# A change to a kernel

A Trainium2 kernel in raw Bass. Each change is traced through the code before it is run; then its result is given, and at the end why.

## The inputs

From the reference program:

~~~python
kernel_name = 'mk_prb_d2_jaxref_r8_9d6a14'
~~~

The reference program's inputs, by name, type and shape:

~~~text
L0_attn_x: float32 [32, 256, 128]
L0_attn_rby: float32 [3]
L0_attn_Wq: float32 [128, 128]
L0_attn_bq: float32 [128]
L0_attn_Wk: float32 [128, 128]
L0_attn_bk: float32 [128]
L0_attn_Wv: float32 [128, 128]
L0_attn_bv: float32 [128]
L0_attn_Wo: float32 [128, 128]
L0_attn_bo: float32 [128]
L0_attn_ln_gamma: float32 [128]
L0_attn_ln_beta: float32 [128]
L0_ffn_Wg: float32 [128, 8]
L0_ffn_W1: float32 [8, 128, 256]
L0_ffn_W2: float32 [8, 256, 128]
L1_attn_qkv_w: float32 [384, 128]
L1_attn_qkv_b: float32 [384]
L1_attn_proj_w: float32 [128, 128]
L1_attn_proj_b: float32 [128]
L1_attn_projection_matrix: float32 [64, 8]
L1_ffn_router_W: float32 [2, 128, 6]
L1_ffn_router_b: float32 [2, 6]
L1_ffn_gate_bias: float32 [2, 6]
L1_ffn_exp_Wup: float32 [6, 128, 128]
L1_ffn_exp_bup: float32 [6, 128]
L1_ffn_exp_Wg: float32 [6, 128, 128]
L1_ffn_exp_bg: float32 [6, 128]
L1_ffn_exp_Wdown: float32 [6, 128, 128]
L1_ffn_exp_bdown: float32 [6, 128]
L1_ffn_share_Wup: float32 [128, 256]
L1_ffn_share_bup: float32 [256]
L1_ffn_share_Wg: float32 [128, 128]
L1_ffn_share_bg: float32 [128]
L1_ffn_share_Wdown: float32 [128, 128]
L1_ffn_share_bdown: float32 [128]
L1_ffn_norm_w: float32 [2, 128]
~~~

## The kernel

This version passes the check below. Parts that the changes do not touch are left out, as marked.

~~~python
import math
from contextlib import ExitStack
import concourse.bass as bass
from concourse import mybir
F32 = mybir.dt.float32
F32R = mybir.dt.float32r
I32 = mybir.dt.int32
ALU = mybir.AluOpType
ACT = mybir.ActivationFunctionType
AX = mybir.AxisListType
P = 128
SEQ = 256
# ... lines 13 to 16 left out
HEADS, HD = 16, 8
# ... lines 18 to 21 left out
BASE = 32
# ... lines 23 to 54 left out
    def __init__(self, eng, sem, base=0):
        self.eng, self.sem, self.base, self.n = eng, sem, base, 0
# ... lines 57 to 66 left out
def carry_wait(core, eng):
    eng.sem_inc(core.passed, 1)
# ... lines 69 to 84 left out
def norm_block(nc, core, x_dram, pack_dram):
    with ExitStack() as ctx:
        sb = lambda name, shape, dt=F32: ctx.enter_context(nc.sbuf_tensor(name, shape, dt))
        sem = lambda name: based(nc, ctx, name)
# ... lines 89 to 108 left out
        def _(sp):
# ... lines 110 to 115 left out
            with sp.Fori(0, TILES // CHUNK // 2 - 1) as i:
                for par in range(2):
                    sp.wait_ge(x_in[par], 16 * i + 16 + BASE)
                    carry_wait(core, sp)
# ... lines 120 to 124 left out
        def _(pool):
            pool.memset(core.minus_half[:, :], -0.5).then_inc(half, 1)
            pool.wait_ge(half, 1 + BASE)
            def inverse_std(c):
                pool.wait_ge(mv_ready, CHUNK * c.n + CHUNK + BASE)
                pool.wait_ge(xn_ready, CHUNK * c.n - CHUNK + BASE)
                carry_wait(core, pool)
# ... lines 132 to 135 left out
                carry_wait(core, pool)
# ... lines 137 to 140 left out
        def _(dve):
            def moments(c):
# ... lines 143 to 147 left out
                carry_wait(core, dve)
# ... lines 149 to 161 left out
        def _(act):
            def move(c):
                act.wait_ge(logits_done, c.n - 1 + BASE)
                for g in range(HALVES):
                    act.wait_ge(turned, HALVES * c.n + g + 1 + BASE)
                    act.activation(xnt[:, c.par, g], ps_t[g][:, :], ACT.Copy).then_inc(xnt_ready, 1)
                    act.activation(core.xnt[:, bass.ds((c.n * HALVES + g) * (GROUP * P), GROUP * P)], ps_t[g][:, :],
                                   ACT.Copy).then_inc(moved, 1)
            def keep(c):
                act.wait_ge(logits_done, c.n + 1 + BASE)
                act.activation(core.probs[:, tiles_of(c), :], ps_l[c.par][:, 0:CHUNK * E0].rearrange("p (t e) -> p t e", e=E0),
                               ACT.Copy).then_inc(logits_kept, 1)
# ... lines 174 to 202 left out
        sem = lambda name: based(nc, ctx, name)
# ... lines 204 to 344 left out
def attention_block(nc, core):
    with ExitStack() as ctx:
        sb = lambda name, shape, dt=F32: ctx.enter_context(nc.sbuf_tensor(name, shape, dt))
        sem = lambda name: based(nc, ctx, name)
# ... lines 349 to 412 left out
        def _(pool):
# ... lines 414 to 438 left out
            def start(q):
                pool.wait_ge(projected, 8 * q.n - 8 + BASE)
                pool.wait_ge(v_made, 2 * q.n - 2 + BASE)
                carry_wait(core, pool)
                pool.tensor_tensor(xpt[:, q.par], core.xnt[:, bass.ds(q.n * SEQ, SEQ)], pe_t[:, :],
                                   ALU.add).then_inc(xpt_ready, 1)
            def upper_half(p, s):
                pool.wait_ge(full_ready, 8 * p.n + s + 1 + BASE)
                pool.wait_ge(split, 8 * p.n + s - 1 + BASE)
                carry_wait(core, pool)
                pool.tensor_copy(upper[:, s % 2], full[:, s % 2]).then_inc(upper_ready, 1)
            def residual(t):
                pool.wait_ge(y_ready, t.n + BASE)
                carry_wait(core, pool)
# ... lines 453 to 459 left out
            def inverse_std(t):
                pool.wait_ge(mv_ready, 2 * t.n + 2 + BASE)
                carry_wait(core, pool)
# ... lines 463 to 465 left out
            def finish(t):
# ... lines 467 to 471 left out
                carry_wait(core, pool)
# ... lines 473 to 488 left out
        def _(sp):
            sp.wait_ge(dve_set, 1 + BASE)
            with sp.Fori(0, BATCH // 2) as i:
                for par in range(2):
                    n = 2 * i + par
                    for pair in range(2):
                        two = slice(2 * pair, 2 * pair + 2)
                        sp.wait_ge(split, 8 * n + 2 * pair + 2 + BASE)
                        carry_wait(core, sp)
                        sp.wait_ge(scored, 8 * n - 12 + 4 * pair + BASE)
                        carry_wait(core, sp)
# ... lines 500 to 505 left out
        def _(dve):
# ... lines 507 to 560 left out
            def sum_y(b):
# ... lines 562 to 569 left out
                carry_wait(core, dve)
# ... lines 571 to 602 left out
        def _(act):
# ... lines 604 to 606 left out
            def biased(p, s, place):
# ... lines 608 to 610 left out
                act.activation(full[:, s % 2], ps_a[place % 2][:, 0:SEQ], ACT.Identity,
                               bias=(bk if isk else bq)[:, g:g + 1], scale=1.0 if isk else factor).then_inc(full_ready, 1)
# ... lines 613 to 616 left out
            def move_o(b, half):
                act.wait_ge(av_done, 8 * b.n + 4 * half + 4 + BASE)
                act.wait_ge(o_turned, 2 * b.n + BASE)
                act.activation(ot[:, 2 * half:2 * half + 2], ps_o[half][:, :].rearrange("p (g q) -> p g q", g=2),
                               ACT.Copy).then_inc(ot_ready, 1)
            def move_at(t):
                act.wait_ge(at_turned, t.n + 1 + BASE)
                act.activation(att[:, :, :].rearrange("p t d -> p (t d)"), ps_o[1][:, 0:256], ACT.Copy).then_inc(att_ready, 1)
# ... lines 625 to 749 left out
def expert_block(nc, core):
    with ExitStack() as ctx:
        sb = lambda name, shape, dt=F32: ctx.enter_context(nc.sbuf_tensor(name, shape, dt))
        sem = lambda name: based(nc, ctx, name)
        pb = lambda name, cols: ctx.enter_context(nc.psum_tensor(name, [P, cols], F32))
        N = GROUP * P
# ... lines 756 to 761 left out
        gate = sb("e_gate", [P, 2, GROUP, E0])
        ps_h = [pb(f"e_ps_h{u}", 512) for u in range(4)]
        ps_y = [pb(f"e_ps_y{u}", 512) for u in range(2)]
        gate_ready, h_made, h_ready, y_made = sem("e_gate_ready"), sem("e_h_made"), sem("e_h_ready"), sem("e_y_made")
# ... lines 766 to 774 left out
        def _(pool):
            with pool.Fori(0, ROUNDS) as i:
                for u in range(2):
# ... lines 778 to 780 left out
                    carry_wait(core, pool)
                    pool.tensor_copy(x_hi[:, u], group).then_inc(x_hi_ready, 1)
                    pool.wait_ge(x_hi_ready, n + 1 + BASE)
                    carry_wait(core, pool)
                    pool.tensor_tensor(x_lo[:, u], group, x_hi[:, u].bitcast(F32), ALU.subtract).then_inc(x_lo_ready, 1)
        @block.tensor
        def _(pe):
            def hidden(n, n_side, e):
                pe.wait_ge(x_lo_ready, n + 1 + BASE)
                for f in range(2):
                    pe.wait_ge(h_ready, (16 * n + 2 * e + f - 3 if e >= 2 else 16 * n) + BASE)
                    product(pe, ps_h[2 * (e % 2) + f][:, :], (w1_hi[:, e, f, :], w1_lo[:, e, f, :]),
                            (x_hi[:, n_side], x_lo[:, n_side])).then_inc(h_made, 1)
            def output(n, e):
                pe.wait_ge(h_ready, 16 * n + 2 * e + 2 + BASE)
# ... lines 796 to 811 left out
        def _(act):
            with act.Fori(0, ROUNDS) as i:
                for u in range(2):
                    n = 2 * i + u
                    for e in range(E0):
                        for f in range(2):
                            act.wait_ge(h_made, 16 * n + 2 * e + f + 1 + BASE)
                            act.wait_ge(y_made, (8 * n + e - 1 if e >= 2 else 8 * n) + BASE)
                            act.activation(hid[:, e % 2, f, :], ps_h[2 * (e % 2) + f][:, :], ACT.Gelu).then_inc(h_ready, 1)
        @block.vector
        def _(dve):
# ... lines 823 to 827 left out
            with dve.Fori(0, ROUNDS) as i:
                for u in range(2):
                    n = 2 * i + u
                    dve.tensor_copy(gate[:, u], core.gates[:, bass.ds(n * GROUP, GROUP), :]).then_inc(gate_ready, 1)
                    dve.wait_ge(gate_ready, n + 1 + BASE)
                    for e in range(E0):
                        dve.wait_ge(y_made, 8 * n + e + 1 + BASE)
                        for t in range(GROUP):
                            ps, out, g = ps_y[e % 2][:, t * P:(t + 1) * P], acc[:, u, t, :], gate[:, u, t, e:e + 1]
# ... lines 837 to 845 left out
def second_block(nc, core, out_dram):
    with ExitStack() as ctx:
        sb = lambda name, shape, dt=F32: ctx.enter_context(nc.sbuf_tensor(name, shape, dt))
        sem = lambda name: based(nc, ctx, name)
        pb = lambda name, cols: ctx.enter_context(nc.psum_tensor(name, [P, cols], F32))
        N = GROUP * P
# ... lines 852 to 854 left out
        EPS = 1e-6
# ... lines 856 to 861 left out
        x_hi = sb("s_x_hi", [P, 2, CYCLES, N], F32R)
# ... lines 863 to 865 left out
        gate_hi = sb("s_gate_hi", [P, STEPS, P], F32R)
        gate_lo = sb("s_gate_lo", [P, STEPS, P], F32R)
        gate_b = sb("s_gate_b", [P, STEPS])
        half_b = sb("s_half_b", [P, STEPS])
        h = sb("s_h", [P, 4, N])
        th = sb("s_th", [P, 2, N])
        h2 = sb("s_h2", [P, 2, N])
        acc = sb("s_acc", [P, 2, GROUP, P])
        down = sb("s_down", [P, STEPS - 1, P])
        msq = sb("s_msq", [P, GROUP])
        rms = sb("s_rms", [P, GROUP])
        sq = sb("s_sq", [P, P])
        g = sb("s_g", [P, GROUP, E1])
        gb = sb("s_gb", [P, GROUP, E1])
        eq = sb("s_eq", [P, GROUP, E1])
        first = sb("s_first", [P, GROUP, E1])
        second = sb("s_second", [P, GROUP, E1])
        top = sb("s_top", [P, GROUP])
        w = sb("s_w", [P, 2, GROUP, 8])
        wt = sb("s_wt", [8, N])
        wp_hi = sb("s_wp_hi", [P, 2, HEADS * M], F32R)
        wp_lo = sb("s_wp_lo", [P, 2, HEADS * M], F32R)
        bp = sb("s_bp", [2, 2, HEADS * M], F32R)
        bp_hi = sb("s_bp_hi", [2, HEADS * M], F32R)
        one_f = sb("s_one_f", [2, P])
        ones = sb("s_ones", [2, P], F32R)
        v = sb("s_v", [P, 2, 2, C, 32])
        fmax = sb("s_fmax", [P, 2, HEADS])
        feat = sb("s_feat", [P, 4, HEADS * M])
        qpt = sb("s_qpt", [P, C, 2, P])
        kvt = sb("s_kvt", [P, 2, P])
        kv = sb("s_kv", [P, C, 32])
        ot = sb("s_ot", [P, 2, 2, P])
        den = sb("s_den", [P, 2, HEADS])
        rec = sb("s_rec", [P, 2, HEADS])
        at = sb("s_at", [P, 2, P])
        att = sb("s_att", [P, 2, P])
        res = sb("s_res", [P, 2, GROUP, P])
        ps_c = pb("s_ps_c", 1024)
        ps_m = pb("s_ps_m", 512)
        ps_u = pb("s_ps_u", 512)
        ps_g = [pb(f"s_ps_g{u}", 512) for u in range(2)]
        ps_d = pb("s_ps_d", 512)
        ps_n = pb("s_ps_n", 512)
        set_pool, set_pe, set_dve, set_act = sem("s_set_pool"), sem("s_set_pe"), sem("s_set_dve"), sem("s_set_act")
        st_ready, mv_ready, ve_ready, rstd_ready = sem("s_st_ready"), sem("s_mv_ready"), sem("s_ve_ready"), sem("s_rstd_ready")
        xn_ready, cur_ready = sem("s_xn_ready"), sem("s_cur_ready")
        c_made, c_read = sem("s_c_made"), sem("s_c_read")
        up_made, h_ready, gate_made, th_ready = sem("s_up_made"), sem("s_h_ready"), sem("s_gate_made"), sem("s_th_ready")
        th_own, h2_ready, down_made, acc_step = sem("s_th_own"), sem("s_h2_ready"), sem("s_down_made"), sem("s_acc_step")
        p_ready = [sem("s_p_ready_even"), sem("s_p_ready_odd")]
        route, tanh_in, tanh_out, w_ready = sem("s_route"), sem("s_tanh_in"), sem("s_tanh_out"), sem("s_w_ready")
        z_made, msq_ready, rms_own, rms_ready = sem("s_z_made"), sem("s_msq_ready"), sem("s_rms_own"), sem("s_rms_ready")
        v_ready, f_own, exped, k_ready = sem("s_v_ready"), sem("s_f_own"), sem("s_exped"), sem("s_k_ready")
        o_own = sem("s_o_own")
        hi_ready, lo_ready = sem("s_hi_ready"), sem("s_lo_ready")
        res_ready, fin_done, written = sem("s_res_ready"), sem("s_fin_done"), sem("s_written")
        JOBS = ("TURN", "GATE", "V", "WT", "KVT", "KV", "OT", "O", "AT", "OUT")
        TURN, GATE, V, WT, KVT, KV, OT, O, AT, OUT = range(len(JOBS))
        made = [sem(f"s_made_{name}") for name in JOBS]
        read = [sem(f"s_read_{name}") for name in JOBS]
        nc.all_engine_barrier()
        block = ctx.enter_context(nc.Block())
        ident = field(core, "ident")
        GROUPS = TILES // GROUP
        TAIL = 5
        CJ = 6
        K0, Q0, K1, TQ0, Q1, TQ1 = range(CJ)
        FEATURES = [(K0, 0, 0), (Q0, 1, 0), (K1, 0, 1), (Q1, 1, 1)]
        tiles = lambda t: slice(t * P, (t + 1) * P)
        weights = lambda name: field(core, name).rearrange("p (e n) -> p e n", n=P)
        up_w, gw_w = weights("up"), weights("gw")
        def step(x):
            if x < NS:
                return (weights("s_up")[:, x, :], field(core, "s_up_b")[:, x:x + 1], field(core, "s_gw"),
                        field(core, "s_gw_b"), E1)
            e = x - NS
            return up_w[:, e, :], field(core, "up_b")[:, e:e + 1], gw_w[:, e, :], field(core, "gw_b")[:, e:e + 1], e
        class Run:
            def __init__(self, i, j):
                self.b, self.j = 4 * i + j, j
                self.side, self.cyc = j % 2, j // 2
                self.group = 2 * i + self.side
        def over_runs(eng, head, slot):
            def window(run, nxt, then):
                for k in range(TAIL, STEPS):
                    slot(k, None, run, nxt)
                for k in range(TAIL):
                    slot(k, run, nxt, then)
            start = Run(0, 0)
            head(start)
            for k in range(TAIL):
                slot(k, None, start, Run(0, 1))
            with eng.Fori(0, GROUPS // 2 - 1) as i:
                for j in range(4):
                    window(Run(i, j), *[Run(i, m) if m < 4 else Run(i + 1, m - 4) for m in (j + 1, j + 2)])
            end = GROUPS // 2 - 1
            for j in range(4):
                window(Run(end, j), *[Run(end, m) if m < 4 else None for m in (j + 1, j + 2)])
        def behind(k, lag, prev, run):
            return (run, k - lag) if k >= lag else (prev, k - lag + STEPS)
        @block.gpsimd
        def _(pool):
            c = Chain(pool, set_pool)
            c.step(pool.tensor_scalar(down[:, 0:E1, :], weights("down"), 0.5, None, ALU.mult))
            c.step(pool.tensor_scalar(down[:, E1, :], field(core, "s_down"), 0.5, None, ALU.mult))
            c.link(pool.memset(v[:, :, :, :, :], 0.0))
            c.step(pool.memset(v[:, :, :, :, HD:HD + 1], 1.0))
            c.step(pool.memset(v[:, :, :, :, 2 * HD + 1:2 * HD + 2], 1.0))
            c.link(pool.memset(w[:, :, :, :], 0.0))
            c.step(pool.memset(w[:, :, :, E1:E1 + 1], float(NS)))
            c.link(pool.memset(one_f[:, :], 1.0))
            c.link(pool.tensor_copy(ones[:, :], one_f[:, :]))
            def silu(r, x):
                pool.wait_ge(h_ready, 8 * r.b + x + 1 + BASE)
                pool.wait_ge(th_ready, 8 * r.b + x + 1 + BASE)
                carry_wait(core, pool)
                pool.tensor_scalar(th[:, x % 2], th[:, x % 2], 1.0, None, ALU.add).then_inc(th_own, 1)
                pool.wait_ge(th_own, 4 * r.b + x // 2 + 1 + BASE)
                pool.tensor_tensor(th[:, x % 2], th[:, x % 2], h[:, x % 4], ALU.mult).then_inc(p_ready[1], 1)
            def inverse_std(r):
                pool.wait_ge(mv_ready, 4 * r.group + 4 + BASE)
                carry_wait(core, pool)
                pool.tensor_scalar(ve[:, :], mv[:, :, 1], 1e-5, None, ALU.add).then_inc(ve_ready, 1)
                pool.wait_ge(ve_ready, r.group + 1 + BASE)
                pool.tensor_tensor(rstd[:, :], ve[:, :], core.minus_half[:, 0:GROUP], ALU.pow).then_inc(rstd_ready, 1)
            def halve(r):
                pool.wait_ge(read[TURN], r.b + 1 + BASE)
                carry_wait(core, pool)
                pool.tensor_copy(x_hi[:, r.side, r.cyc], curt[:, r.side, r.cyc]).then_inc(hi_ready, 1)
                pool.wait_ge(hi_ready, r.b + 1 + BASE)
                pool.tensor_tensor(x_lo[:, r.side, r.cyc], curt[:, r.side, r.cyc], x_hi[:, r.side, r.cyc].bitcast(F32),
                                   ALU.subtract).then_inc(lo_ready, 1)
            def head(r):
                inverse_std(r)
                halve(r)
            def slot(k, prev, run, nxt):
                r, x = behind(k, 1, prev, run)
                if r and x % 2:
                    silu(r, x)
                if k == 5 and nxt:
                    halve(nxt)
                if k == 1 and nxt and nxt.cyc == 0:
                    inverse_std(nxt)
                if k == 2 and prev:
                    pool.wait_ge(msq_ready, 4 * prev.b + 4 + BASE)
                    carry_wait(core, pool)
                    pool.tensor_scalar(msq[:, :], msq[:, :], 1.0 / P, EPS, ALU.mult, ALU.add).then_inc(rms_own, 1)
                    pool.wait_ge(rms_own, prev.b + 1 + BASE)
                    pool.tensor_tensor(rms[:, :], msq[:, :], core.minus_half[:, 0:GROUP], ALU.pow).then_inc(rms_ready, 1)
                if k == 4 and prev and prev.cyc == 1:
                    pool.wait_ge(cur_ready, 4 * prev.b + 4 + BASE)
                    pool.wait_ge(read[OUT], prev.b + 1 + BASE)
                    pool.tensor_tensor(res[:, prev.side], res[:, prev.side], cur[:, prev.side, CYCLES],
                                       ALU.add).then_inc(fin_done, 1)
                if k == 7 and run.cyc == 0:
                    pool.wait_ge(written, 16 * run.group - 16 + BASE)
                    carry_wait(core, pool)
                    pool.tensor_tensor(res[:, run.side], core.x[:, bass.ds(run.group * GROUP, GROUP), :],
                                       field(core, "pb").unsqueeze(1).broadcast_to([P, GROUP, P]),
                                       ALU.add).then_inc(res_ready, 1)
            over_runs(pool, head, slot)
        @block.sync
        def _(sp):
            out = out_dram.rearrange("(t p) d -> p t d", p=P)
            with sp.Fori(0, GROUPS // 2) as i:
                for side in range(2):
                    sp.wait_ge(fin_done, 2 * i + side + 1 + BASE)
                    carry_wait(core, sp)
                    sp.dma_start(out[:, bass.ds((2 * i + side) * GROUP, GROUP), :], res[:, side]).then_inc(written, 16)
                    sp.wait_ge(written, 16 * (2 * i + side) + 16 + BASE)
                    carry_wait(core, sp)
            sp.wait_ge(written, 16 * GROUPS + BASE)
        @block.vector
        def _(dve):
            scale = 1.0 / math.sqrt(HD)
            c = Chain(dve, set_dve)
            for i in range(2):
                dve.wait_ge(set_pe, 2 * i + 1 + BASE)
                c.link(dve.tensor_scalar(wp_hi[:, i, :], ps_c[:, :], scale, None, ALU.mult))
                c.link(dve.scalar_tensor_tensor(wp_lo[:, i, :], ps_c[:, :], scale, wp_hi[:, i, :].bitcast(F32),
                                                ALU.mult, ALU.subtract))
                dve.wait_ge(set_pe, 2 * i + 2 + BASE)
                c.link(dve.tensor_scalar(bp_hi[:, :], ps_c[0:2, :], scale, None, ALU.mult))
                lo = qpt[0:2, :, :, :].rearrange("p a b c -> p (a b c)")[:, 0:HEADS * M]
                c.link(dve.tensor_scalar(lo, ps_c[0:2, :], scale, None, ALU.mult))
                c.link(dve.scalar_tensor_tensor(bp[:, i, :], bp_hi[:, :].bitcast(F32),
                                                field(core, "bias_lo")[0:2, :], lo, ALU.mult, ALU.add))
            dve.wait_ge(set_pe, 5 + BASE)
            c.link(dve.tensor_copy(feat[:, 0, :], ps_c[:, :]))
            dve.wait_ge(set_pe, 6 + BASE)
            gates = ps_c[:, :].rearrange("p (x n) -> p x n", n=P)
            c.link(dve.tensor_copy(gate_hi[:, :, :], gates))
            c.link(dve.tensor_tensor(gate_lo[:, :, :], gates, gate_hi[:, :, :].bitcast(F32), ALU.subtract))
            c.link(dve.tensor_tensor(gate_b[:, NS:STEPS], ps_m[:, NS:STEPS], field(core, "gw_b"), ALU.add))
            c.link(dve.tensor_scalar(gate_b[:, 0:NS], ps_m[:, 0:NS], field(core, "s_gw_b"), None, ALU.add))
            c.link(dve.tensor_scalar(half_b[:, :], gate_b[:, :], 0.5, None, ALU.mult))
            for to, x in ((slice(0, NS), weights("s_up")), (slice(NS, STEPS), up_w)):
                c.link(dve.tensor_copy(up_hi[:, to, :], x))
                c.link(dve.tensor_tensor(up_lo[:, to, :], x, up_hi[:, to, :].bitcast(F32), ALU.subtract))
            dve.wait_ge(set_pool, 9 + BASE)
            def best(own, out):
                rev = field(core, "rev_expert")[:, 0:E1].unsqueeze(1).broadcast_to([P, GROUP, E1])
                over_top = top[:, :].unsqueeze(2).broadcast_to([P, GROUP, E1])
                own.link(dve.tensor_reduce(top[:, :], gb[:, :, :], AX.X, ALU.max))
                own.link(dve.tensor_tensor(eq[:, :, :], gb[:, :, :], over_top, ALU.is_equal))
                own.link(dve.tensor_tensor(eq[:, :, :], eq[:, :, :], rev, ALU.mult))
                own.link(dve.tensor_reduce(top[:, :], eq[:, :, :], AX.X, ALU.max))
                own.link(dve.tensor_tensor(out, eq[:, :, :], over_top, ALU.is_equal))
            def logits(r):
                wide = field(core, "router_b")[:, r.cyc * E1:(r.cyc + 1) * E1].unsqueeze(1).broadcast_to([P, GROUP, E1])
                dve.wait_ge(made[GATE], r.b + 1 + BASE)
                dve.tensor_tensor(g[:, :, :], ps_m[:, 0:GROUP * E1].rearrange("p (t e) -> p t e", e=E1), wide,
                                  ALU.add).then_inc(read[GATE], 1)
            def router(r):
                own = Chain(dve, route, 15 * r.b)
                wide = field(core, "gate_b")[:, r.cyc * E1:(r.cyc + 1) * E1].unsqueeze(1).broadcast_to([P, GROUP, E1])
                dve.wait_ge(read[GATE], r.b + 1 + BASE)
                own.link(dve.tensor_tensor(gb[:, :, :], g[:, :, :], wide, ALU.add))
                best(own, first[:, :, :])
                own.link(dve.scalar_tensor_tensor(gb[:, :, :], first[:, :, :], -3e38, gb[:, :, :], ALU.mult, ALU.add))
                best(own, second[:, :, :])
                own.link(dve.tensor_tensor(eq[:, :, :], first[:, :, :], second[:, :, :], ALU.subtract))
                own.link(dve.tensor_tensor(gb[:, :, :], g[:, :, :], eq[:, :, :], ALU.mult))
                dve.tensor_reduce(top[:, :], gb[:, :, :], AX.X, ALU.add).then_inc(tanh_in, 1)
            def routed(r):
                own = Chain(dve, route, 15 * r.b + 14)
                dve.wait_ge(tanh_out, r.b + 1 + BASE)
                own.link(dve.tensor_tensor(eq[:, :, :], eq[:, :, :], top[:, :].unsqueeze(2).broadcast_to([P, GROUP, E1]), ALU.mult))
                dve.tensor_tensor(gb[:, :, :], first[:, :, :], second[:, :, :], ALU.add).then_inc(w_ready, 1)
                dve.wait_ge(w_ready, 3 * r.b + 1 + BASE)
                dve.tensor_tensor(gb[:, :, :], gb[:, :, :], eq[:, :, :], ALU.add).then_inc(w_ready, 1)
                dve.wait_ge(w_ready, 3 * r.b + 2 + BASE)
                dve.wait_ge(made[WT], r.b + BASE)
                dve.tensor_scalar(w[:, r.side, :, 0:E1], gb[:, :, :], 0.5, None, ALU.mult).then_inc(w_ready, 1)
            def silu(r, x):
                if x % 2 == 0:
                    dve.wait_ge(h_ready, 8 * r.b + x + 1 + BASE)
                    dve.wait_ge(th_ready, 8 * r.b + x + 1 + BASE)
                    dve.scalar_tensor_tensor(th[:, x % 2], th[:, x % 2], 1.0, h[:, x % 4], ALU.add,
                                             ALU.mult).then_inc(p_ready[0], 1)
                dve.wait_ge(p_ready[x % 2], 4 * r.b + x // 2 + 1 + BASE)
                dve.wait_ge(down_made, 8 * r.b + x - 1 + BASE)
                dve.scalar_tensor_tensor(h2[:, x % 2], ps_g[x % 2][:, :], gate_b[:, x:x + 1], th[:, x % 2],
                                         ALU.add, ALU.mult).then_inc(h2_ready, 1)
            def gather(r, x):
                if x == NS - 1:
                    dve.wait_ge(z_made, r.b + 1 + BASE)
                    for t in range(GROUP):
                        dve.tensor_tensor(acc[:, r.side, t, :], cur[:, r.side, r.cyc, t, :], ps_d[:, tiles(t)],
                                          ALU.add).then_inc(acc_step, 1)
                    return
                e = x - NS
                dve.wait_ge(down_made, 8 * r.b + x + 1 + BASE)
                dve.wait_ge(w_ready, 3 * r.b + 3 + BASE)
                for t in range(GROUP):
                    dve.wait_ge(acc_step, SUMS * r.b + 4 * e + 1 + t + BASE)
                    dve.scalar_tensor_tensor(acc[:, r.side, t, :], ps_d[:, tiles(t)], w[:, r.side, t, e:e + 1], acc[:, r.side, t, :],
                                             ALU.mult, ALU.add).then_inc(acc_step, 1)
            def rms_norm(r):
                dve.wait_ge(rms_ready, r.b + 1 + BASE)
                for t in range(GROUP):
                    dve.scalar_tensor_tensor(cur[:, r.side, r.cyc + 1, t, :], acc[:, r.side, t, :], rms[:, t:t + 1],
                                             weights("norm_w")[:, r.cyc, :], ALU.mult, ALU.mult).then_inc(cur_ready, 1)
            def feature(r, i):
                job, _, _ = FEATURES[i]
                ps = ps_c[:, :].rearrange("p (h m) -> p h m", m=M)
                dve.wait_ge(c_made, CJ * r.b + job + 1 + BASE)
                dve.tensor_reduce(fmax[:, i % 2, :], ps, AX.X, ALU.max).then_inc(f_own, 1)
                dve.wait_ge(f_own, 4 * r.b + i + 1 + BASE)
                dve.tensor_tensor(feat[:, i].rearrange("p (h m) -> p h m", m=M), ps,
                                  fmax[:, i % 2, :].unsqueeze(2).broadcast_to([P, HEADS, M]), ALU.subtract).then_inc(c_read, 1)
            def values(r):
                dve.wait_ge(made[V], r.b + 1 + BASE)
                for t in range(2):
                    ins = dve.tensor_tensor(v[:, r.side, t, :, 0:2 * HD + 2].rearrange("p c (a r) -> p c a r", a=2)[:, :, :, 0:HD],
                                            ps_m[:, tiles(t)].rearrange("p (c a r) -> p c a r", c=C, a=2),
                                            field(core, "vb").rearrange("p (c a r) -> p c a r", c=C, a=2), ALU.add)
                    ins.then_inc(v_ready if t == 0 else read[V], 1)
            def kv_mask(r):
                dve.wait_ge(made[KV], r.b + 1 + BASE)
                dve.tensor_tensor(kv[:, :, :].rearrange("p c r -> p (c r)"), ps_n[:, 0:256], field(core, "kv_mask"),
                                  ALU.mult).then_inc(read[KV], 1)
            def normalise(r):
                ps = ps_m[:, :].rearrange("p (t c r) -> p t c r", t=2, c=C)
                own = Chain(dve, o_own, 4 * r.b)
                dve.wait_ge(made[O], r.b + 1 + BASE)
                for t in range(2):
                    dens = ps[:, t, :, 0:18].rearrange("p c (a r) -> p c a r", a=2)[:, :, :, HD]
                    own.step(dve.tensor_scalar(den[:, t, :].rearrange("p (c a) -> p c a", a=2), dens, 64 * EPS, None, ALU.add))
                dve.wait_ge(o_own, 4 * r.b + 2 + BASE)
                own.link(dve.reciprocal(rec[:, :, :], den[:, :, :]))
                for t in range(2):
                    dve.tensor_tensor(at[:, t].rearrange("p (c a r) -> p c a r", c=C, a=2),
                                      ps[:, t, :, 0:18].rearrange("p c (a r) -> p c a r", a=2)[:, :, :, 0:HD],
                                      rec[:, t, :].rearrange("p (c a) -> p c a", a=2).unsqueeze(3).broadcast_to([P, C, 2, HD]),
                                      ALU.mult).then_inc(o_own if t == 0 else read[O], 1)
            def finish(r):
                dve.wait_ge(made[OUT], r.b + 1 + BASE)
                dve.wait_ge(res_ready, r.group + 1 + BASE)
                two = slice(2 * r.cyc, 2 * r.cyc + 2)
                dve.tensor_tensor(res[:, r.side, two, :], ps_n[:, 0:256].rearrange("p (t d) -> p t d", t=2),
                                  res[:, r.side, two, :], ALU.add).then_inc(read[OUT], 1)
            def moments(r):
                for t in range(GROUP):
                    dve.bn_stats(stats[:, t, :], core.x[:, r.group * GROUP + t, :]).then_inc(st_ready, 1)
                dve.wait_ge(st_ready, 4 * r.group + 4 + BASE)
                carry_wait(core, dve)
                for t in range(GROUP):
                    dve.bn_aggr(mv[:, t, :], stats[:, t, :]).then_inc(mv_ready, 1)
            def norm(r):
                dve.wait_ge(rstd_ready, r.group + 1 + BASE)
                for t in range(GROUP):
                    dve.tensor_scalar(cur[:, r.side, 0, t, :], core.x[:, r.group * GROUP + t, :], mv[:, t, 0:1],
                                      rstd[:, t:t + 1], ALU.subtract, ALU.mult).then_inc(xn_ready, 1)
            def head(r):
                moments(r)
                norm(r)
                values(r)
                logits(r)
                router(r)
            def slot(k, prev, run, nxt):
                r, x = behind(k, 1, prev, run)
                if r:
                    silu(r, x)
                if k == 0 and run:
                    routed(run)
                r, x = behind(k, 2, prev, run)
                if r and x >= NS - 1:
                    gather(r, x)
                if k == 0 and prev:
                    normalise(prev)
                if k == 3 and prev:
                    finish(prev)
                    rms_norm(prev)
                if nxt and nxt.cyc == 0:
                    if k == 0:
                        moments(nxt)
                    if k == 2:
                        norm(nxt)
                if k == 5 and nxt:
                    values(nxt)
                if k == 6:
                    kv_mask(run)
                    if nxt:
                        logits(nxt)
                if k == 7 and nxt:
                    router(nxt)
                if run and k in (0, 1, 2, 4):
                    feature(run, {0: 0, 1: 1, 2: 2, 4: 3}[k])
            over_runs(dve, head, slot)
        @block.scalar
        def _(act):
            act.wait_ge(set_pool, 9 + BASE)
            act.wait_ge(set_dve, 20 + BASE)
            def up(r, x):
                act.wait_ge(up_made, 8 * r.b + x + 1 + BASE)
                act.wait_ge(p_ready[x % 2], 4 * r.b + x // 2 - 1 + BASE)
                act.activation(h[:, x % 4], ps_u[:, :], ACT.Identity, bias=step(x)[1]).then_inc(h_ready, 1)
            def tanh(r, x):
                act.wait_ge(gate_made, 8 * r.b + x + 1 + BASE)
                act.wait_ge(h2_ready, 8 * r.b + x - 1 + BASE)
                act.activation(th[:, x % 2], ps_g[x % 2][:, :], ACT.Tanh, bias=half_b[:, x:x + 1],
                               scale=0.5).then_inc(th_ready, 1)
            def exp(r, i):
                job, kq, t = FEATURES[i]
                act.wait_ge(c_read, CJ * r.b + job + 1 + BASE)
                act.activation(feat[:, i], feat[:, i], ACT.Exp).then_inc(exped, 1)
                if kq == 0:
                    act.wait_ge(exped, 4 * r.b + i + 1 + BASE)
                    act.activation(feat[:, i], feat[:, i], ACT.Copy, bias=8 * EPS).then_inc(k_ready, 1)
            def q_turned(r, t):
                job = TQ1 if t else TQ0
                act.wait_ge(c_made, CJ * r.b + job + 1 + BASE)
                act.wait_ge(made[OT], r.b + BASE)
                act.activation(qpt[:, :, t, :], ps_c[:, :].rearrange("p (c n) -> p c n", c=C), ACT.Copy,
                               bias=8 * EPS).then_inc(c_read, 1)
            def move(r, job, out, ps):
                act.wait_ge(made[job], r.b + 1 + BASE)
                act.activation(out, ps, ACT.Copy).then_inc(read[job], 1)
            def turn(r):
                move(r, TURN, curt[:, r.side, r.cyc], ps_m[:, :])
            def head(r):
                turn(r)
                top_tanh(r)
            def top_tanh(r):
                act.wait_ge(tanh_in, r.b + 1 + BASE)
                act.activation(top[:, :], top[:, :], ACT.Tanh, scale=0.5).then_inc(tanh_out, 1)
            def slot(k, prev, run, nxt):
                if run:
                    tanh(run, k)
                    up(run, k)
                if k == 1 and prev:
                    move(prev, AT, att[:, :, :].rearrange("p t n -> p (t n)"), ps_n[:, 0:256])
                if run:
                    if k == 1:
                        move(run, WT, wt[:, :], ps_m[0:8, :])
                    if k == 5:
                        move(run, KVT, kvt[:, :, :].rearrange("p a n -> p (a n)"), ps_n[:, 0:256])
                    if k == 7:
                        move(run, OT, ot[:, :, :, :].rearrange("p a t n -> p (a t n)"), ps_n[:, :])
                    if k in (1, 2, 3, 5):
                        exp(run, {1: 0, 2: 1, 3: 2, 5: 3}[k])
                    if k in (3, 6):
                        q_turned(run, k // 6)
                if k == 4 and nxt:
                    turn(nxt)
                if k == 7 and nxt:
                    top_tanh(nxt)
                if k == 2 and prev:
                    act.wait_ge(acc_step, SUMS * prev.b + SUMS + BASE)
                    for t in range(GROUP):
                        act.wait_ge(msq_ready, 4 * prev.b + t + BASE)
                        act.activation(sq[:, :], acc[:, prev.side, t, :], ACT.Square, accum_out=msq[:, t:t + 1]).then_inc(msq_ready, 1)
            over_runs(act, head, slot)
        @block.tensor
        def _(pe):
# ... lines 1283 to 1323 left out
            def comb(r, i):
                job, kq, t = FEATURES[i]
                pe.wait_ge(c_read, CJ * r.b + job + BASE)
                for j in range(2):
                    cols = slice(512 * j, 512 * j + 512)
                    product(pe, ps_c[:, cols], tokens(r, t)[1:], (wp_hi[:, kq, cols], wp_lo[:, kq, cols]), stop=False)
                    last = pe.matmul(ps_c[:, cols], ones[:, :], bp[:, kq, cols], start=False, stop=True)
                last.then_inc(c_made, 1)
            def turn_q(r, t):
                job = TQ1 if t else TQ0
                pe.wait_ge(c_read, CJ * r.b + job + BASE)
                pe.wait_ge(exped, 4 * r.b + 2 + 2 * t + BASE)
                for c in range(C):
                    last = pe.transpose(ps_c[:, tiles(c)], feat[:, 2 * t + 1, tiles(c)], ident)
                last.then_inc(c_made, 1)
# ... lines 1339 to 1363 left out
                    for j in range(4):
                        c = 4 * a + j
                        last = pe.matmul(ps_n[32 * j:32 * j + 32, 256 * a:256 * a + 256], kv[:, c, :],
                                         qpt[:, c, :, :].rearrange("p t n -> p (t n)"), start=True, stop=True)
                last.then_inc(made[OT], 1)
            def turn_attended(r):
                pe.wait_ge(read[OT], r.b + 1 + BASE)
                for t in range(2):
                    for a in range(2):
                        last = pe.transpose(ps_m[:, tiles(2 * t + a)], ot[:, a, t, :], ident)
                last.then_inc(made[O], 1)
            def turn_output(r):
                for t in range(2):
                    last = pe.transpose(ps_n[:, tiles(t)], at[:, t, :], ident)
                last.then_inc(made[AT], 1)
            def project(r):
                for t in range(2):
                    last = pe.matmul(ps_n[:, tiles(t)], att[:, t, :], field(core, "pw"), start=True, stop=True)
                last.then_inc(made[OUT], 1)
            def gate(r, x):
                pe.wait_ge(h2_ready, 8 * r.b + x - 1 + BASE)
                if x == 0:
                    pe.wait_ge(lo_ready, r.b + 1 + BASE)
                product(pe, ps_g[x % 2][:, :], (gate_hi[:, x, :], gate_lo[:, x, :]),
                        (x_hi[:, r.side, r.cyc], x_lo[:, r.side, r.cyc])).then_inc(gate_made, 1)
            def up(r, x):
                pe.wait_ge(h_ready, 8 * r.b + x + BASE)
                product(pe, ps_u[:, :], (up_hi[:, x, :], up_lo[:, x, :]),
                        (x_hi[:, r.side, r.cyc], x_lo[:, r.side, r.cyc])).then_inc(up_made, 1)
            def down_step(r, x):
                pe.wait_ge(h2_ready, 8 * r.b + x + 1 + BASE)
                pe.wait_ge(acc_step, SUMS * r.b + (4 * (x - NS) + 4 if x >= NS else 0) + BASE)
                for t in range(GROUP):
                    last = pe.matmul(ps_d[:, tiles(t)], h2[:, x % 2, tiles(t)],
                                     down[:, step(x)[4], :], start=(x == 0 and t == 0) or x >= NS, stop=x >= NS,
                                     skip_group_check=True)
                last.then_inc(down_made, 1)
            def biases(r):
                pe.wait_ge(read[WT], r.b + 1 + BASE)
                for t in range(GROUP):
                    last = pe.matmul(ps_d[:, tiles(t)], wt[:, tiles(t)], field(core, "down_b")[0:8, :], start=False,
                                     stop=t == GROUP - 1, skip_group_check=True)
                last.then_inc(z_made, 1)
            def head(r):
                turn(r)
                after(TURN, r.b + 1)
                values(r)
# ... lines 1411 to 1416 stand in the diff
                    if x == NS - 1:
# ... lines 1418 to 1423 stand in the diff
                    after(OT, prev.b + 1)
                    turn_attended(prev)
                if k == 1:
                    if prev:
                        after(O, prev.b + 1)
                        turn_output(prev)
                    else:
                        after(GATE, run.b + 1)
                    if run:
                        turn_weights(run)
                if k == 2 and prev:
                    after(AT, prev.b + 1)
                    project(prev)
                if k == 4 and nxt:
                    after(WT, run.b + 1)
                    turn(nxt)
                if k == 5:
                    after(OUT, run.b)
                    key_values(run)
                    if nxt:
                        after(TURN, nxt.b + 1)
                        values(nxt)
                if k == 6:
                    after(KVT, run.b + 1)
                    turn_key_values(run)
                    if nxt:
                        after(V, nxt.b + 1)
                        logits(nxt)
# ... lines 1452 to 1461 stand in the diff
    with ExitStack() as ctx:
        sb = lambda name, shape, dt=F32: ctx.enter_context(nc.sbuf_tensor(name, shape, dt))
        core.passed = ctx.enter_context(nc.semaphore("passed"))
        core.x = sb("x", [P, TILES, P])
        core.pack = sb("pack", [P, PACK])
        core.minus_half = sb("minus_half", [P, 16])
        with ExitStack() as ctx0:
            sb = lambda name, shape, dt=F32: ctx0.enter_context(nc.sbuf_tensor(name, shape, dt))
            core.pack_0 = sb("pack_0", [P, PACK_0])
            core.xnt = sb("xnt", [P, TILES * P])
            core.mean = sb("mean", [P, TILES])
            core.rstd = sb("rstd", [P, TILES])
            core.probs = sb("probs", [P, TILES, E0])
            core.gates = sb("gates", [P, TILES, E0])
            norm_block(nc, core, x, pack)
            choice_block(nc, core)
            attention_block(nc, core)
            if debug and stop == 3:
                debug(nc, core, out)
                return
            expert_block(nc, core)
            if debug and stop == 4:
                debug(nc, core, out)
                return
        second_block(nc, core, out)
def _pack(v):
    import numpy as np
    f = np.float32
    put = {}
    p = np.arange(P)
    put["ident"] = np.eye(P, dtype=f)
    put["same_expert"] = (p[:, None] % E0 == p[None, :] % E0).astype(f)
    c = np.arange(512)
    token = ((c[None, :] // P) * 16 + p[:, None] // E0) * P + c[None, :] % P
    put["rev_index"] = (TILES * P - token).astype(f)
    put["rev_expert"] = np.broadcast_to((E0 - np.arange(E0)).astype(f), (P, E0))
    put["positions"] = np.broadcast_to(np.arange(SEQ, dtype=f), (P, SEQ))
    put["inv_base"] = (10000.0 ** (-2.0 * (p - p % 2) / P)).astype(f)[:, None]
    put["phase"] = np.where(p % 2 == 1, np.pi / 2, 0.0).astype(f)[:, None]
    put["lo_q"] = -((p % 32 // 8) == 2).astype(f)[:, None]
    put["lo_k"] = -((p % 32 // 8) == 1).astype(f)[:, None]
    put["ones_k"] = ((p % 32 == 24) | (p % 32 == 25)).astype(f)[:, None]
    put["bias_lo"] = -(p == 1).astype(f)[:, None]
    cc = np.arange(256) % 32
    put["kv_mask"] = ((cc[None, :] // 9 == p[:, None] // 64) & (cc[None, :] < 18)).astype(f)
    wide = lambda a: np.broadcast_to(np.asarray(a).reshape(1, -1), (P, np.asarray(a).size))
    put["rby"] = wide(v["L0_attn_rby"])
# ... lines 1509 to 1562 left out
~~~

## The check

Each version is built for the chip and then run in the instruction-level simulator with its race detector on. The run must end, and the outputs must be finite and agree with the reference within bounds. A version can fail by a data race, a semaphore race, a deadlock, NaN or inf, wrong values, a read of memory that it has not written, or a refusal by the build. The simulator fills memory that was never written with NaN and refuses most reads of bytes that still belong to an earlier tile. The race detector takes semaphore waits and drains, with what follows from them, as order. Queue order serves between TensorE's matmuls and transposes, except in the row-tile case below; on another engine it does not order a compute instruction's write after an earlier compute instruction's read, whatever the distance. It also counts as data races, when nothing orders them, two engines on one PSUM bank and 32-partition quadrant, reads included; two matmuls from different row tiles of one tiling mode into one bank and quadrant; and two Pool instructions in which different Q7 cores both read or both write the same 16 partitions, the cores being counted from each operand's start partition. A wait on an engine's compute instruction covers its earlier compute instructions. Most reads of SBUF or PSUM bytes last written under another tensor's name are refused, padding included.

## Change 1, to the kernel above

~~~diff
--- before.py
+++ after.py
@@ -1411,6 +1411,10 @@
                 after(V, r.b + 1)
                 logits(r)
             def slot(k, prev, run, nxt):
+                if run and k in (0, 1, 2, 4):
+                    comb(run, {0: 0, 1: 1, 2: 2, 4: 3}[k])
+                if run and k in (3, 6):
+                    turn_q(run, k // 6)
                 r, x = behind(k, 2, prev, run)
                 if r:
                     down_step(r, x)
@@ -1418,6 +1422,7 @@
                         biases(r)
                 if run:
                     gate(run, k)
+                if run:
                     up(run, k)
                 if k == 0 and prev:
                     after(GATE, prev.b + 2) if run else after(WT, prev.b + 1)
@@ -1452,10 +1457,6 @@
                 if k == 7:
                     after(KV, run.b + 1)
                     attend(run)
-                if run and k in (0, 1, 2, 4):
-                    comb(run, {0: 0, 1: 1, 2: 2, 4: 3}[k])
-                if run and k in (3, 6):
-                    turn_q(run, k // 6)
             over_runs(pe, head, slot)
 def build(nc, x, pack, out, debug=None, stop=None):
     core = Core()
~~~

### Trace

1. The diff, hunk by hunk.
   - Hunk 1 puts `comb(run, ...)` (k 0, 1, 2, 4) and `turn_q(run, k // 6)` (k 3, 6) first in the PE `slot`. They touch `ps_c`, `x_hi`/`x_lo` through `tokens(r, t)[1:]`, `wp_hi`, `wp_lo`, `bp`, `ones`, `feat`, `c_read`, `exped`, `c_made`.
   - Hunk 2 repeats `if run:` before `up`.
   - Hunk 3 removes those calls from the end of `slot`.

2. Hunk 2: `gate(run, k)` and `up(run, k)` still run under the same condition in the same order. Nothing alters.

3. Does the earlier place make a wait cycle on `ps_c`? Run b emits jobs K0, Q0, K1, TQ0, Q1, TQ1 at k = 0, 1, 2, 3, 4, 6, waiting for `c_read` 6b, 6b+1, up to 6b+5.
   - At k=1, 6b+1 comes from the DVE's `feature(run, 0)` in its slot 0, after `normalise(prev)`, which needs `made[O]`; PE emits `turn_attended(prev)` in slot 0.
   - At k=2, 6b+2 comes from DVE slot 1, whose `gather(prev, 7)` needs `down_step(prev, 7)` from PE slot 1.
   - At k=3, 6b+3 comes from DVE slot 2, and `exped` 4b+2 from ACT slot 2.
   - At k=4, 6b+4 comes from ACT's `q_turned` in slot 3, behind `tanh(run, 3)` and `up(run, 3)`, which PE slot 3 feeds.
   - At k=6, 6b+5 comes from DVE slot 4, and `exped` 4b+4 from ACT slot 5.
   - The next run's k=0 wants the old TQ1 read, ACT slot 6. Each producer needs only an earlier PE slot, so no cycle forms.

4. `ps_c` overwrite: `comb` and `turn_q` carry their own `c_read` waits, and job order is unchanged. `turn_q` reads `feat[:, 2t+1]` after its own `exped` wait. Those stay covered.

5. Operands of `comb`: who guards `x_hi` and `x_lo`? Pool's `halve` writes them, ending `.then_inc(lo_ready, 1)`. The printed PE wait is in `gate`: `if x == 0: pe.wait_ge(lo_ready, r.b + 1 + BASE)`. Formerly `gate(run, 0)` preceded `comb(run, 0)`; now `comb(run, 0)` is first and itself waits only for `c_read`. Is another path left?

6. Middle trip, run 4 from run 3. Pool emits `halve(nxt)` at k=5 and then `silu(r, 5)` at k=6, which increments `p_ready[1]`. The DVE's `silu(run, 5)` waits for that and increments `h2_ready`. PE's `down_step(run, 5)` at k=7 waits `h2_ready` 8*3+6 = 30. A wait on an engine's compute instruction covers its earlier compute instructions, so Pool's `halve` is ordered before `comb` of run 4. The steady state is closed by this chain, and the last run likewise.

7. First trip, run 0. `over_runs` calls `head(start)`, then `slot(0, None, start, Run(0, 1))`. With k=0, `behind(0, 2, None, run)` gives (None, 6), so no `down_step` precedes. `comb` waits `c_read >= 0 + BASE`, met at once. PE's `head` printed `after(TURN, 1)` and `after(V, 1)`.
   - `read[TURN]` comes from ACT's `move`. Pool's `halve` waits for that same increment, so it starts beside PE's `values`.
   - `read[V]` comes from the DVE, whose waits reach Pool through `rstd_ready`; in Pool's `head`, `inverse_std` stands before `halve`, so that does not cover it.
   - The setup waits precede both.
   No printed path orders `halve(0)` before the first `comb`.

8. Could the left-out `values`, `logits` or `tokens` hold a `lo_ready` wait? Those lines are left out. The printed `lo_ready` wait at `gate`'s x=0 would then be needless, and `tokens(r, t)[1:]` suggests a different first element serves those jobs. The printed lines leave the pair open.

9. What would be seen first? `x_hi` and `x_lo` of run 0 are unwritten before `halve`, so a really early PE read would meet unwritten or another tensor's bytes. But PE must pass `values`, the DVE's two adds and `logits` first, while Pool needs only a copy and a subtract over 512 columns. Pool probably finishes sooner in time, leaving an unordered write and read for the detector. The Trainium skill's architecture page says engines run in parallel and are joined only by semaphores.

10. Forecast: deadlock and `ps_c` reuse close. The fault met first is at run 0, k=0: PE reads `x_hi`/`x_lo` with Pool's writes unordered, a data race; an unwritten read is the lesser alternative.

Verdict before the run: it fails with a data race (chance of passing: 8 in 100).

### Result

The version failed with a data race.

~~~text
RaceCondition: Single-core race (core 0)
READ(s_x_hi) without proper synchronization with prior op WRITE(s_x_hi) which is Pool instruction #647, but this READ is only synchronized with Pool instructions through #646.
Prior Instruction I-5430 :  PL TensorCopy out=[dt.float32r@s_x_hi_set:[[2048, 128], [1, 512]]] in=[dt.float32@s_curt_set:[[2048, 128], [1, 512]]]  update:S[s_hi_ready]++1
Current Instruction I-9159 :  PE Matmult wait:S[s_c_read]>=32 out=[dt.float32@s_ps_c_set:[[1024, 128], [1, 512]]] in=[dt.float32r@s_wp_hi_set:[[2048, 128], [1, 512]], dt.float32r@s_x_hi_set:[[2048, 128], [1, 128]]] start_tensor_calc=True stop_tensor_calc=False tile_size=(128, 128) tile_position=(0, 0) 
~~~

## Trying a fix

Step 7: Pool instruction #647 is the `tensor_copy` in `halve(0)` writing `s_x_hi`; PE's `Matmult` in `comb`, waiting only for `s_c_read` 32, is covered through #646. The first `comb` needs the `lo_ready` wait; one there covers both halves and keeps the new place.

~~~diff
--- before.py
+++ after.py
@@ -1325,4 +1325,6 @@
                 job, kq, t = FEATURES[i]
                 pe.wait_ge(c_read, CJ * r.b + job + BASE)
+                if i == 0:
+                    pe.wait_ge(lo_ready, r.b + 1 + BASE)
                 for j in range(2):
                     cols = slice(512 * j, 512 * j + 512)
~~~

`lo_ready` at r.b + 1 follows both Pool writes, since the subtract itself waits for `hi_ready`; later `comb` calls follow in PE order. No cycle appears: `halve(nxt)` at k=5 needs only ACT's turn from slot 4, and run 0's `halve` needs only the heads. The next `lo_ready` increment follows a later PE turn, so the count is safe. The remaining risk is a hidden second race from the earlier `comb` or `turn_q`, which looks small. Chance of passing: 89 in 100.

The patched version passed the check.

The pass confirms that `lo_ready` supplies the missing order; no chip ran it. It cures the fault and keeps the earlier place, giving up only a `comb(run, 0)` start before the split. Step 6's chain already orders later runs, so the wait repeats there, as does `gate`'s at x=0. The wait could also stand before `comb` in `slot`. The forecast's "needs only ACT's turn" is false: Pool first passes `silu`'s `h_ready` and `th_ready` waits, the `msq_ready` wait at k=2 and, behind a run with `cyc` 1, the `cur_ready` and `read[OUT]` waits at k=4. The pass shows that no cycle results.

## Why change 1 failed

The deciding rule is from the architecture page of the Trainium skill: engines run independently, and unsynchronised access to one memory is a real hazard. PE queue order protects an operand only behind a PE wait on its producer or on something ordered after that producer, as in step 6's chain. Before the change `gate(run, 0)` stood ahead of `comb(run, 0)`, and its `lo_ready` wait covered the Pool copy too. A chip may multiply by an unwritten or half-written `x_hi`; not run.

The trace in hindsight. Step 7 decided it. It is right that no `down_step` precedes the first `comb`, but its reason is wrong: in the changed `slot`, `comb` precedes the `behind(k, 2, prev, run)` line, so the (None, 6) cannot matter to it. What matters is that no earlier `slot` call precedes run 0's, whereas later runs have the `down_step` of the slot before.

Step 6 holds: its count is 8*3 + 5 + 1 = 30.

Step 8 rested on left-out lines; the result settles that none of them orders the copy before this read. Step 9's expectation that Pool finishes first was a guess; the report of a race, not of an unwritten read, fits it but does not prove it. The patched version bears out step 3's finding that the earlier place makes no wait cycle.

To carry over. When a consumer is moved ahead of a neighbour on the same engine, check whether that neighbour carried the only wait for its operands. Test the first trip separately, since later trips may be ordered by a chain that the first lacks.
